# A change to a kernel

A Trainium2 kernel in Tile. Each change is traced through the code before it is run; then its result is given, and at the end why.

## The inputs

From the reference program:

~~~python
kernel_name = 'mk_adj_ffn_d2_adj_256_032f1b'
~~~

The reference program's inputs, by name, type and shape:

~~~text
x: float32 [128, 64, 256]
adj: int32 [128, 64, 64]
L0_gnn_W: float32 [256, 256]
L0_gnn_a: float32 [512, 1]
L0_ffn_router_w: float32 [8, 256]
L0_ffn_w1: float32 [8, 256, 256]
L0_ffn_b1: float32 [8, 256]
L0_ffn_w2: float32 [8, 256, 256]
L0_ffn_b2: float32 [8, 256]
L1_gnn_W: float32 [256, 256]
L1_gnn_a: float32 [512, 1]
L1_ffn_Wg: float32 [256, 8]
L1_ffn_bg: float32 [8]
L1_ffn_bias: float32 [8]
L1_ffn_W1: float32 [8, 256, 512]
L1_ffn_b1: float32 [8, 512]
L1_ffn_W2: float32 [8, 512, 256]
L1_ffn_b2: float32 [8, 256]
~~~

## The kernel

This version passes the check below. Lines that stand in the diff are not repeated here, as marked.

~~~python
from contextlib import ExitStack
# ... lines 2 to 14 stand in the diff
KD = D // P
E = 8
# ... lines 17 to 24 stand in the diff
    tc: tile.TileContext,
    x: bass.AP,
    adj: bass.AP,
    gnn_w: list,
    gnn_a: list,
    router: list,
    w1: list,
    b1: list,
    w2: list,
    b2: list,
    bg: bass.AP,
    gbias: bass.AP,
# ... lines 37 to 84 stand in the diff
                nc.tensor.transpose(
                    pt[:, k * P : (k + 1) * P], gw[l][:, k, o * P : (o + 1) * P], ident
                )
            nc.vector.tensor_copy(wt[:, o, :], pt)
        for k in range(KD):
            pa = ps_c.tile([P, 2], F32, tag="c", name=f"pa{l}_{k}")
            for o in range(KD):
                nc.tensor.matmul(
                    pa,
                    lhsT=wt[:, o, k * P : (k + 1) * P],
                    rhs=av[:, o, :],
# ... lines 96 to 206 stand in the diff
                    lhsT=xt[:, k, t * P : (t + 1) * P],
                    rhs=gw[l][:, k, :],
                    start=(k == 0),
                    stop=(k == KD - 1),
                )
            if t % 2 == 0:
# ... lines 213 to 253 stand in the diff
                nc.tensor.matmul(
                    po[:, j, :],
                    lhsT=pT[:, 2 * h + j, :],
                    rhs=wh[:, 2 * h + j, 0:D],
# ... lines 258 to 276 stand in the diff
                nc.tensor.matmul(
                    pl[:, t, :],
                    lhsT=tT[:, k, t * P : (t + 1) * P],
                    rhs=rw[l][:, k, :],
                    start=(k == 0),
                    stop=(k == KD - 1),
                )
# ... lines 284 to 409 stand in the diff
    from concourse.bass_utils import run_bass_kernel_spmd as _run
    a = {n: _np.ascontiguousarray(v) for n, v in inputs.items()}
    def laid(v):
        return _np.ascontiguousarray(v)
    def scores(v):
        return laid(v.reshape(2, KD, P).transpose(2, 1, 0))
    def hidden(v):
        return laid(v.reshape(E, -1, P).transpose(2, 0, 1))
    nc = _bacc.Bacc("TRN2", target_bir_lowering=False, num_devices=1)
    arrays = {}
    def given(name, v):
        arrays[f"in_{name}_dram"] = v
        return nc.dram_tensor(
            f"in_{name}_dram", v.shape, mybir.dt.from_np(v.dtype), kind="ExternalInput"
        ).ap()
    n, g, d = a["x"].shape
    args = [
        given("x", a["x"].reshape(n * g, d)),
        given("adj", a["adj"].reshape(n * g, g)),
        [given(f"gnn_w{l}", a[f"L{l}_gnn_W"]) for l in range(2)],
        [given(f"gnn_a{l}", scores(a[f"L{l}_gnn_a"])) for l in range(2)],
        [given("router0", laid(a["L0_ffn_router_w"].T)), given("router1", a["L1_ffn_Wg"])],
        [given("w1_0", a["L0_ffn_w1"]), given("w1_1", a["L1_ffn_W1"])],
        [given("b1_0", hidden(a["L0_ffn_b1"])), given("b1_1", hidden(a["L1_ffn_b1"]))],
        [given("w2_0", a["L0_ffn_w2"]), given("w2_1", a["L1_ffn_W2"])],
        [given("b2_0", a["L0_ffn_b2"]), given("b2_1", a["L1_ffn_b2"])],
        given("bg", a["L1_ffn_bg"]),
        given("bias", a["L1_ffn_bias"]),
    ]
    out = nc.dram_tensor("out_dram", (n * g, d), F32, kind="ExternalOutput").ap()
    with tile.TileContext(nc) as tc:
        adj_ffn_kernel(tc, *args, out)
    r = _run(nc, [arrays], core_ids=[0])
    return r.results[0]["out_dram"].reshape(n, g, d)
~~~

## The check

Each version is built for the chip and then run in the instruction-level simulator with its race detector on. The run must end, and the outputs must be finite and agree with the reference within bounds. A version can fail by a data race, a semaphore race, a deadlock, NaN or inf, wrong values, a read of memory that it has not written, or a refusal by the build. The simulator fills memory that was never written with NaN and refuses most reads of bytes that still belong to an earlier tile. Tile gives a tile its slot at its first write; tiles of one tag take their slots in the order in which the code first writes them, while other ready work may be reordered; a deadlock over slots is found when the kernel is built. The race detector takes semaphore waits and drains, with what follows from them, as order. Queue order serves between TensorE's matmuls and transposes, except in the row-tile case below; on another engine it does not order a compute instruction's write after an earlier compute instruction's read, whatever the distance. It also counts as data races, when nothing orders them, two engines on one PSUM bank and 32-partition quadrant, reads included; two matmuls from different row tiles of one tiling mode into one bank and quadrant; and two Pool instructions in which different Q7 cores both read or both write the same 16 partitions, the cores being counted from each operand's start partition. A wait on an engine's compute instruction covers its earlier compute instructions. Most reads of SBUF or PSUM bytes last written under another tensor's name are refused, padding included.

## Change 1, to the kernel above

~~~diff
--- before.py
+++ after.py
@@ -2,13 +2,14 @@
 import concourse.bass as bass
 import concourse.tile as tile
 from concourse import mybir
-from concourse.masks import make_identity
+from concourse.masks import make_identity, make_upper_triangular
 from concourse._compat import with_exitstack
 F32 = mybir.dt.float32
 I32 = mybir.dt.int32
 AF = mybir.ActivationFunctionType
 ALU = mybir.AluOpType
 AX = mybir.AxisListType
+SP = mybir.EngineType.SP
 P = 128
 NG = 64
 D = 256
@@ -17,8 +18,13 @@
 TT = 4
 TB = TT * P
 NEG_BIG = 9000000000000000.0
+POS_BIG = 1e38
 LN_EPS = 1e-5
 ALPHA = 0.2
+SL = 256
+ST = SL // P
+ROW = D + 2
+META = D
 @with_exitstack
 def adj_ffn_kernel(
     ctx: ExitStack,
@@ -37,48 +43,86 @@
     out: bass.AP,
 ):
     nc = tc.nc
-    NB = x.shape[0] // TB
+    N = x.shape[0]
+    NT = N // P
+    NB = N // TB
+    CAP = N + SL
+    NS = 2 * N // SL + E - 1
+    DUMP = 2 * N
     HC = [w.shape[2] // P for w in w1]
+    O2 = [KD * h * P for h in HC]
+    OB2 = [o + h * D for o, h in zip(O2, HC)]
+    OB1 = [o + D for o in OB2]
+    WC = [o + h for o, h in zip(OB1, HC)]
     const = ctx.enter_context(tc.tile_pool(name="const", bufs=1))
-    xpool = ctx.enter_context(tc.tile_pool(name="xpool", bufs=4))
-    mpool = ctx.enter_context(tc.tile_pool(name="mpool", bufs=3))
     work = ctx.enter_context(tc.tile_pool(name="work", bufs=2))
     small = ctx.enter_context(tc.tile_pool(name="small", bufs=2))
-    hpool = ctx.enter_context(tc.tile_pool(name="hpool", bufs=2))
-    ps_c = ctx.enter_context(tc.tile_pool(name="ps_c", bufs=3, space=bass.MemoryType.PSUM))
-    ps_h = ctx.enter_context(tc.tile_pool(name="ps_h", bufs=3, space=bass.MemoryType.PSUM))
-    ps_y = ctx.enter_context(tc.tile_pool(name="ps_y", bufs=2, space=bass.MemoryType.PSUM))
+    slot = ctx.enter_context(tc.tile_pool(name="slot", bufs=2))
+    ps_c = ctx.enter_context(tc.tile_pool(name="ps_c", bufs=4, space=bass.MemoryType.PSUM))
+    ps_s = ctx.enter_context(tc.tile_pool(name="ps_s", bufs=1, space=bass.MemoryType.PSUM))
     x_t = x.rearrange("(b t p) d -> b p t d", t=TT, p=P)
     adj_t = adj.rearrange("(b t p) j -> b p t j", t=TT, p=P)
     out_t = out.rearrange("(b t p) d -> b p t d", t=TT, p=P)
-    def load_block(b):
-        xb = xpool.tile([P, TT, D], F32, tag="xb", name=f"xb_{b}")
-        nc.sync.dma_start(out=xb, in_=x_t[b])
-        ai = work.tile([P, TT, NG], I32, tag="adj", name=f"adj_{b}")
-        nc.sync.dma_start(out=ai, in_=adj_t[b])
-        return xb, ai
-    first = load_block(0)
+    def dram(name, shape):
+        return nc.dram_tensor(name, shape, F32, kind="Internal").ap()
+    lists = [dram(f"lists{l}", (E * CAP + E * SL, ROW)) for l in range(2)]
+    res = [dram(f"res{l}", (2 * N + SL, D)) for l in range(2)]
+    xres = [dram(f"xres{l}", (N, D)) for l in range(2)]
+    wcat = [dram(f"wcat{l}", (E, P, WC[l])) for l in range(2)]
+    res_t = [r[0 : 2 * N, :].rearrange("(b t p k) d -> b p t (k d)", t=TT, p=P, k=2) for r in res]
+    xres_t = [r.rearrange("(b t p) d -> b p t d", t=TT, p=P) for r in xres]
     ident = const.tile([P, P], F32, name="ident")
     make_identity(nc, ident)
-    eps = const.tile([P, 1], F32, name="eps")
-    nc.gpsimd.memset(eps, LN_EPS)
+    imod = const.tile([P, NG], F32, name="imod")
+    nc.gpsimd.tensor_tensor(imod, ident[:, 0:NG], ident[:, NG : 2 * NG], ALU.add)
+    same = const.tile([P, P], F32, name="same")
+    nc.gpsimd.memset(same, 0.0)
+    for g in range(2):
+        r = slice(g * NG, (g + 1) * NG)
+        nc.gpsimd.memset(same[r, r], 1.0)
+    before = const.tile([P, P], F32, name="before")
+    make_upper_triangular(nc, before, 1.0, diag=False)
+    ones = const.tile([P, P], F32, name="ones")
+    nc.gpsimd.memset(ones, 1.0)
+    nhalf = const.tile([P, TT], F32, name="nhalf")
+    nc.gpsimd.memset(nhalf, -0.5)
     order = const.tile([P, E], F32, name="order")
+    eidx = const.tile([P, E], F32, name="eidx")
+    start = const.tile([P, E], F32, name="start")
+    upto = const.tile([P, E, E], F32, name="upto")
+    nc.gpsimd.memset(upto, 0.0)
     for e in range(E):
         nc.gpsimd.memset(order[:, e : e + 1], float(E - e))
-    p_bd = [const.tile([P, TT, P], F32, name=f"p_bd{i}") for i in range(2)]
-    for t in p_bd:
+        nc.gpsimd.memset(eidx[:, e : e + 1], float(e))
+        nc.gpsimd.memset(start[:, e : e + 1], float(e * CAP))
+        nc.gpsimd.memset(upto[:, e, 0 : e + 1], 1.0)
+    def counted(name, shape, pattern, base, mult):
+        ti = const.tile(shape, I32, name=f"{name}_i")
+        nc.gpsimd.iota(ti, pattern=pattern, base=base, channel_multiplier=mult)
+        t = const.tile(shape, F32, name=name)
+        nc.vector.tensor_copy(t, ti)
+        return t
+    token2 = counted("token2", [P, NT], [[2 * P, NT]], 0, 2)
+    steps = counted("steps", [P, N // SL], [[SL, N // SL]], 0, 0)
+    snum = counted("snum", [P, NS], [[1, NS]], 0, 0)
+    pad = const.tile([P, ST, ROW], F32, name="pad")
+    nc.gpsimd.memset(pad, 0.0)
+    padm = counted("padm", [P, ST], [[P, ST]], DUMP - 1, 1)
+    nc.vector.tensor_copy(pad[:, :, META : META + 1], padm.unsqueeze(2))
+    nc.gpsimd.memset(pad[:, :, META + 1 : META + 2], -1.0)
+    padrow = counted("padrow", [P, ST], [[P, ST]], 0, 1)
+    pT_bd = [const.tile([P, TT, P], F32, name=f"pT_bd{i}") for i in range(2)]
+    for t in pT_bd:
         nc.gpsimd.memset(t, 0.0)
     gw = []
-    ga2 = []
     for l in range(2):
-        gw.append(const.tile([P, KD, D + 1], F32, name=f"gw{l}"))
-        ga2.append(const.tile([P, KD, P], F32, name=f"ga2_{l}"))
+        gw.append(const.tile([P, KD, D + 2], F32, name=f"gw{l}"))
         av = const.tile([P, KD, 2], F32, name=f"av{l}")
         nc.sync.dma_start(
             out=gw[l][:, :, 0:D], in_=gnn_w[l].rearrange("(k p) f -> p k f", p=P)
         )
         nc.sync.dma_start(out=av, in_=gnn_a[l])
-        wt = work.tile([P, KD, D], F32, tag="wh", name=f"wt{l}", bufs=1)
+        wt = work.tile([P, KD, D], F32, tag="xt", name=f"wt{l}")
         for o in range(KD):
             pt = ps_c.tile([P, D], F32, tag="c", name=f"pwt{l}_{o}")
             for k in range(KD):
@@ -96,111 +140,85 @@
                     start=(o == 0),
                     stop=(o == KD - 1),
                 )
-            wa = const.tile([P, 2], F32, name=f"wa{l}_{k}")
-            nc.vector.tensor_copy(wa, pa)
-            nc.vector.tensor_copy(gw[l][:, k, D : D + 1], wa[:, 0:1])
-            nc.vector.tensor_copy(ga2[l][:, k, :], wa[:, 1:2].to_broadcast([P, P]))
-    rw, b1s, b2s, w1s, w2s = [], [], [], [], []
+            nc.vector.tensor_copy(gw[l][:, k, D : D + 2], pa)
+    rw = []
     for l in range(2):
         t = const.tile([P, KD, E], F32, name=f"rw{l}")
-        nc.gpsimd.dma_start(out=t, in_=router[l].rearrange("(k p) e -> p k e", p=P))
+        nc.sync.dma_start(out=t, in_=router[l].rearrange("(k p) e -> p k e", p=P))
         rw.append(t)
-        t = const.tile([E, D], F32, name=f"b2_{l}")
-        nc.gpsimd.dma_start(out=t, in_=b2[l])
-        b2s.append(t)
-        t = const.tile([P, E, HC[l]], F32, name=f"b1_{l}")
-        nc.gpsimd.dma_start(out=t, in_=b1[l])
-        b1s.append(t)
-        w1s.append([])
-        w2s.append([])
+    gb2 = const.tile([P, 2, E], F32, name="gb2")
+    nc.sync.dma_start(out=gb2[:, 0, :], in_=bg.partition_broadcast(P))
+    nc.sync.dma_start(out=gb2[:, 1, :], in_=gbias.partition_broadcast(P))
+    def gather_weights(l):
+        q = nc.scalar
         for e in range(E):
-            t = const.tile([P, KD, HC[l] * P], F32, name=f"w1_{l}_{e}")
-            nc.gpsimd.dma_start(out=t, in_=w1[l][e].rearrange("(k p) f -> p k f", p=P))
-            w1s[l].append(t)
-            t = const.tile([P, HC[l], D], F32, name=f"w2_{l}_{e}")
-            nc.gpsimd.dma_start(out=t, in_=w2[l][e].rearrange("(k p) f -> p k f", p=P))
-            w2s[l].append(t)
-    gate_bias = const.tile([P, 2, E], F32, name="gate_bias")
-    nc.gpsimd.dma_start(out=gate_bias[:, 0, :], in_=bg.partition_broadcast(P))
-    nc.gpsimd.dma_start(out=gate_bias[:, 1, :], in_=gbias.partition_broadcast(P))
-    def mask_of(b, ai):
-        m = mpool.tile([P, TT, NG], F32, tag="m", name=f"m_{b}")
-        nc.vector.tensor_scalar(m, ai, 0.0, None, ALU.is_gt)
-        neg = mpool.tile([P, TT, NG], F32, tag="neg", name=f"neg_{b}")
-        nc.vector.tensor_scalar(neg, m, 1.0, NEG_BIG, ALU.subtract, ALU.mult)
-        return m, neg
-    def layernorm(xb, tag, name):
+            q.dma_start(
+                out=wcat[l][e, :, 0 : O2[l]].rearrange("p (k f) -> p k f", k=KD),
+                in_=w1[l][e].rearrange("(k p) f -> p k f", p=P),
+            )
+            q.dma_start(
+                out=wcat[l][e, :, O2[l] : OB2[l]].rearrange("p (k f) -> p k f", k=HC[l]),
+                in_=w2[l][e].rearrange("(k p) f -> p k f", p=P),
+            )
+        tb = work.tile([P, E, D], F32, tag="b2", name=f"tb{l}", bufs=1)
+        q.dma_start(
+            out=tb,
+            in_=b2[l].rearrange("e d -> (e d)").partition_broadcast(P).rearrange(
+                "p (e d) -> p e d", e=E
+            ),
+        )
+        if l == 0:
+            nc.vector.tensor_scalar(tb, tb, -1.0, None, ALU.add)
+        q.dma_start(out=wcat[l][:, :, OB2[l] : OB1[l]].rearrange("e p d -> p e d"), in_=tb)
+        t1 = work.tile([P, E, HC[l]], F32, tag="b1", name=f"t1_{l}")
+        q.dma_start(out=t1, in_=b1[l])
+        with nc.allow_non_contiguous_dma(reason="a few words of bias"):
+            q.dma_start(out=wcat[l][:, :, OB1[l] : WC[l]].rearrange("e p f -> p e f"), in_=t1)
+    def mask_of(b):
+        ai = work.tile([P, TT, NG], I32, tag="adj", name=f"adj_{b}")
+        nc.sync.dma_start(out=ai, in_=adj_t[b])
+        m = work.tile([P, TT, NG], F32, tag="cap", name=f"cap_{b}")
+        nc.gpsimd.tensor_scalar(m, ai, 0.0, POS_BIG, ALU.is_gt, ALU.mult)
+        nc.gpsimd.tensor_scalar(m, m, NEG_BIG, None, ALU.subtract)
+        return m
+    def layernorm(xb, outs, name):
         st = small.tile([P, TT, 6], F32, tag="st", name=f"st_{name}")
         mv = small.tile([P, TT, 2], F32, tag="mv", name=f"mv_{name}")
         for t in range(TT):
             nc.vector.bn_stats(st[:, t, :], xb[:, t, :])
             nc.vector.bn_aggr(mv[:, t, :], st[:, t, :])
-        sd = small.tile([P, TT], F32, tag="sd", name=f"sd_{name}")
-        nc.scalar.activation(sd, mv[:, :, 1], AF.Sqrt, bias=eps)
+        ve = small.tile([P, TT], F32, tag="ve", name=f"ve_{name}")
+        nc.vector.tensor_scalar(ve, mv[:, :, 1], LN_EPS, None, ALU.add)
         rs = small.tile([P, TT], F32, tag="rs", name=f"rs_{name}")
-        nc.vector.reciprocal(rs, sd)
-        xn = work.tile([P, TT, D], F32, tag=tag, name=f"xn_{name}", bufs=1)
-        for t in range(TT):
-            nc.vector.tensor_scalar(
-                xn[:, t, :],
-                xb[:, t, :],
-                mv[:, t, 0:1],
-                rs[:, t : t + 1],
-                ALU.subtract,
-                ALU.mult,
-            )
-        return xn
-    def transposed(xn, tag, name, bufs=1):
-        xt = work.tile([P, KD, TB], F32, tag=tag, name=f"xt_{name}", bufs=bufs)
+        nc.gpsimd.tensor_tensor(rs, ve, nhalf, ALU.pow)
+        nb = small.tile([P, TT], F32, tag="nb", name=f"nb_{name}")
+        nc.vector.scalar_tensor_tensor(nb, mv[:, :, 0], -1.0, rs, ALU.mult, ALU.mult)
+        for t in range(TT):
+            nc.scalar.activation(
+                outs(t), xb[:, t, :], AF.Identity, bias=nb[:, t : t + 1], scale=rs[:, t : t + 1]
+            )
+    def transposed(src, tag, name):
+        xt = work.tile([P, KD, TB], F32, tag=tag, name=f"xt_{name}")
         for k in range(KD):
             pt = ps_c.tile([P, TB], F32, tag="c", name=f"pt_{name}_{k}")
             for t in range(TT):
                 nc.tensor.transpose(
-                    pt[:, t * P : (t + 1) * P], xn[:, t, k * P : (k + 1) * P], ident
+                    pt[:, t * P : (t + 1) * P], src[:, t, k * P : (k + 1) * P], ident
                 )
             if k % 2 == 0:
                 nc.vector.tensor_copy(xt[:, k, :], pt)
             else:
                 nc.scalar.copy(xt[:, k, :], pt)
         return xt
-    def largest(lg, name):
-        mx = small.tile([P, TT], F32, tag="mx", name=f"mx_{name}", bufs=4)
-        nc.vector.tensor_reduce(mx, lg, AX.X, ALU.max)
-        eq = small.tile([P, TT, E], F32, tag="eq", name=f"eq_{name}")
-        nc.vector.tensor_tensor(
-            eq, lg, mx.unsqueeze(2).to_broadcast([P, TT, E]), ALU.is_equal
-        )
-        nc.vector.tensor_tensor(
-            eq, eq, order.unsqueeze(1).to_broadcast([P, TT, E]), ALU.mult
-        )
-        mo = small.tile([P, TT], F32, tag="mo", name=f"mo_{name}")
-        nc.vector.tensor_reduce(mo, eq, AX.X, ALU.max)
-        oh = small.tile([P, TT, E], F32, tag="oh", name=f"oh_{name}", bufs=4)
-        nc.vector.tensor_tensor(
-            oh, eq, mo.unsqueeze(2).to_broadcast([P, TT, E]), ALU.is_equal
-        )
-        return mx, oh
-    def attend(l, b, xb, mask):
+    def attend(l, b, xb, xs):
         name = f"g{l}_{b}"
-        m, neg = mask
-        xn = layernorm(xb, "xn", name)
-        yield
+        m = mask_of(b)
+        xn = work.tile([P, TT, D], F32, tag="xn", name=f"xn_{name}")
+        layernorm(xs, lambda t: xn[:, t, :], name)
         xt = transposed(xn, "xt", name)
-        yield
-        ps2 = ps_c.tile([P, TT, P], F32, tag="c", name=f"ps2_{name}")
-        for k in range(KD):
-            nc.tensor.matmul(
-                ps2.rearrange("p t j -> p (t j)"),
-                lhsT=ga2[l][:, k, :],
-                rhs=xt[:, k, :],
-                start=(k == 0),
-                stop=(k == KD - 1),
-            )
-        s2 = work.tile([P, TT, P], F32, tag="s2", name=f"s2_{name}")
-        nc.scalar.copy(s2, ps2)
-        wh = work.tile([P, TT, D + 1], F32, tag="wh", name=f"wh_{name}", bufs=1)
-        for t in range(TT):
-            pw = ps_c.tile([P, D + 1], F32, tag="c", name=f"pw_{name}_{t}")
+        wh = work.tile([P, TT, D + 2], F32, tag="wh", name=f"wh_{name}")
+        for t in range(TT):
+            pw = ps_c.tile([P, D + 2], F32, tag="c", name=f"pw_{name}_{t}")
             for k in range(KD):
                 nc.tensor.matmul(
                     pw,
@@ -213,41 +231,46 @@
                 nc.vector.tensor_copy(wh[:, t, :], pw)
             else:
                 nc.scalar.copy(wh[:, t, :], pw)
-            if t % 2 == 1:
-                yield
+        sm2 = work.tile([P, TT, NG], F32, tag="sm2", name=f"sm2_{name}")
+        nc.gpsimd.tensor_tensor(
+            sm2,
+            imod.unsqueeze(1).to_broadcast([P, TT, NG]),
+            wh[:, :, D + 1 : D + 2].to_broadcast([P, TT, NG]),
+            ALU.mult,
+        )
+        pe = ps_c.tile([P, TT, NG], F32, tag="c", name=f"pe_{name}")
+        nc.tensor.matmul(pe, lhsT=same, rhs=sm2, start=True, stop=False)
+        nc.tensor.matmul(
+            pe,
+            lhsT=ident,
+            rhs=wh[:, :, D : D + 1].to_broadcast([P, TT, NG]),
+            start=False,
+            stop=True,
+        )
         ee = work.tile([P, TT, NG], F32, tag="ee", name=f"ee_{name}")
-        for g in range(2):
-            r = slice(g * NG, (g + 1) * NG)
-            nc.vector.tensor_tensor(
-                ee[r], s2[r, :, r], wh[r, :, D : D + 1].to_broadcast([NG, TT, NG]), ALU.add
-            )
         if l == 1:
+            nc.scalar.copy(ee, pe)
             nc.vector.scalar_tensor_tensor(ee, ee, ALPHA, ee, ALU.mult, ALU.max)
-        nc.vector.tensor_tensor(ee, ee, m, ALU.mult)
-        nc.vector.tensor_tensor(ee, ee, neg, ALU.add)
+            nc.vector.tensor_tensor(ee, ee, m, ALU.min)
+        else:
+            nc.vector.tensor_tensor(ee, pe, m, ALU.min)
         mx = small.tile([P, TT], F32, tag="emx", name=f"emx_{name}")
-        nc.vector.tensor_reduce(mx, ee, AX.X, ALU.max)
-        nc.vector.tensor_tensor(
-            ee, ee, mx.unsqueeze(2).to_broadcast([P, TT, NG]), ALU.subtract
-        )
-        nc.scalar.activation(ee, ee, AF.Exp)
+        nc.vector.tensor_reduce(mx, ee, AX.X, ALU.max, negate=True)
         sm = small.tile([P, TT], F32, tag="esm", name=f"esm_{name}")
-        nc.vector.tensor_reduce(sm, ee, AX.X, ALU.add)
-        nc.vector.reciprocal(sm, sm)
-        pb = p_bd[l]
-        for g in range(2):
-            r = slice(g * NG, (g + 1) * NG)
-            nc.vector.tensor_tensor(
-                pb[r, :, r], ee[r], sm[r].unsqueeze(2).to_broadcast([NG, TT, NG]), ALU.mult
-            )
-        yield
-        yield
-        pp = ps_c.tile([P, TT, P], F32, tag="c", name=f"pp_{name}")
-        for t in range(TT):
-            nc.tensor.transpose(pp[:, t, :], pb[:, t, :], ident)
-        pT = work.tile([P, TT, P], F32, tag="s2", name=f"pT_{name}")
-        nc.vector.tensor_copy(pT, pp)
-        yield
+        for t in range(TT):
+            nc.scalar.activation(
+                ee[:, t, :], ee[:, t, :], AF.Exp, bias=mx[:, t : t + 1],
+                accum_out=sm[:, t : t + 1],
+            )
+        rc = small.tile([P, TT], F32, tag="erc", name=f"erc_{name}")
+        nc.vector.reciprocal(rc, sm)
+        nc.vector.tensor_tensor(ee, ee, rc.unsqueeze(2).to_broadcast([P, TT, NG]), ALU.mult)
+        pp = ps_c.tile([NG, TT, P], F32, tag="c", name=f"pp_{name}")
+        for t in range(TT):
+            nc.tensor.transpose(pp[:, t, :], ee[:, t, :], ident)
+        pT = pT_bd[b % 2]
+        nc.vector.tensor_copy(pT[0:NG, :, 0:NG], pp[:, :, 0:NG])
+        nc.scalar.copy(pT[NG:P, :, NG:P], pp[:, :, NG:P])
         for h in range(TT // 2):
             po = ps_c.tile([P, 2, D], F32, tag="c", name=f"po_{name}_{h}")
             for j in range(2):
@@ -258,19 +281,41 @@
                     start=True,
                     stop=True,
                 )
-            xh = xb[:, 2 * h : 2 * h + 2, :]
+            r = slice(2 * h, 2 * h + 2)
             ex = work.tile([P, 2, D], F32, tag="ex", name=f"ex_{name}_{h}")
-            nc.vector.tensor_scalar(ex, po, 0.0, None, ALU.min)
-            nc.vector.scalar_tensor_tensor(xh, po, 0.0, xh, ALU.max, ALU.add)
-            nc.scalar.activation(ex, ex, AF.Exp)
-            nc.vector.scalar_tensor_tensor(xh, ex, -1.0, xh, ALU.add, ALU.add)
-        yield
-    def route(l, b, xb, got):
+            nc.scalar.activation(ex, po, AF.Exp)
+            nc.vector.scalar_tensor_tensor(xb[:, r, :], po, 0.0, xs[:, r, :], ALU.max, ALU.add)
+            nc.vector.scalar_tensor_tensor(
+                xb[:, r, :], ex, 1.0, xb[:, r, :], ALU.min, ALU.add
+            )
+    def largest(lg, name):
+        mx = small.tile([P, TT], F32, tag="mx", name=f"mx_{name}", bufs=4)
+        nc.vector.tensor_reduce(mx, lg, AX.X, ALU.max)
+        eq = small.tile([P, TT, E], F32, tag="eq", name=f"eq_{name}")
+        nc.vector.tensor_tensor(
+            eq, lg, mx.unsqueeze(2).to_broadcast([P, TT, E]), ALU.is_equal
+        )
+        nc.vector.tensor_tensor(
+            eq, eq, order.unsqueeze(1).to_broadcast([P, TT, E]), ALU.mult
+        )
+        mo = small.tile([P, TT], F32, tag="mo", name=f"mo_{name}", bufs=4)
+        nc.vector.tensor_reduce(mo, eq, AX.X, ALU.max)
+        oh = small.tile([P, TT, E], F32, tag="oh", name=f"oh_{name}", bufs=4)
+        nc.vector.tensor_tensor(
+            oh, eq, mo.unsqueeze(2).to_broadcast([P, TT, E]), ALU.is_equal
+        )
+        return mx, mo, oh
+    cs = [const.tile([P, NT, 2], F32, name=f"cs{l}") for l in range(2)]
+    base = [start, start]
+    scatters = {}
+    def unordered(group, ins, keep=()):
+        tc.declare_no_dep(ins.ins, group=group, reason="rows of different tokens")
+        tc.add_to_no_dep_group(group, ins.ins)
+    def route(l, b, xb):
         name = f"r{l}_{b}"
-        tn = layernorm(xb, "xn", name)
-        yield
-        tT = transposed(tn, f"tT{l}", name, bufs=2)
-        yield
+        tn = work.tile([P, TT, ROW], F32, tag="tn", name=f"tn_{name}")
+        layernorm(xb, lambda t: tn[:, t, 0:D], name)
+        tT = transposed(tn, "tT", name)
         pl = ps_c.tile([P, TT, E], F32, tag="c", name=f"pl_{name}")
         for t in range(TT):
             for k in range(KD):
@@ -284,126 +329,237 @@
         lg = small.tile([P, TT, E], F32, tag="lg", name=f"lg_{name}")
         if l == 0:
             nc.vector.tensor_copy(lg, pl)
+            nc.gpsimd.tensor_tensor(xb, xb, tn[:, :, 0:D], ALU.add)
         else:
-            nc.vector.tensor_tensor(
-                lg, pl, gate_bias[:, 0:1, :].to_broadcast([P, TT, E]), ALU.add
-            )
-            nc.vector.tensor_tensor(
-                lg, lg, gate_bias[:, 1:2, :].to_broadcast([P, TT, E]), ALU.add
-            )
-        m1, oh1 = largest(lg, f"{name}a")
+            nc.vector.tensor_tensor(lg, pl, gb2[:, 0:1, :].to_broadcast([P, TT, E]), ALU.add)
+            nc.vector.tensor_tensor(lg, lg, gb2[:, 1:2, :].to_broadcast([P, TT, E]), ALU.add)
+        nc.sync.dma_start(out=xres_t[l][b], in_=xb)
+        m1, o1, oh1 = largest(lg, f"{name}a")
         l2 = small.tile([P, TT, E], F32, tag="l2", name=f"l2_{name}")
         nc.vector.scalar_tensor_tensor(l2, oh1, -1e30, lg, ALU.mult, ALU.add)
-        m2, oh2 = largest(l2, f"{name}b")
+        m2, o2, oh2 = largest(l2, f"{name}b")
+        mm = small.tile([P, TT, E], F32, tag="mm", name=f"mm_{name}")
+        nc.vector.tensor_tensor(mm, oh1, oh2, ALU.add)
+        pn = ps_c.tile([P, 2, TT * E], F32, tag="c", name=f"pn_{name}")
+        mf = mm.rearrange("p t e -> p (t e)")
+        nc.tensor.matmul(pn[:, 0, :], lhsT=before, rhs=mf, start=True, stop=True)
+        nc.tensor.matmul(pn[:, 1, :], lhsT=ones, rhs=mf, start=True, stop=True)
+        at = small.tile([P, TT + 1, E], F32, tag="at", name=f"at_{name}")
+        nc.vector.tensor_copy(at[:, 0, :], base[l])
+        for t in range(TT):
+            nc.vector.tensor_tensor(
+                at[:, t + 1, :], at[:, t, :], pn[:, 1, t * E : (t + 1) * E], ALU.add
+            )
+        base[l] = at[:, TT, :]
+        ps = small.tile([P, TT, E], F32, tag="ps", name=f"ps_{name}")
+        nc.vector.tensor_tensor(
+            ps, pn[:, 0, :].rearrange("p (t e) -> p t e", e=E), at[:, 0:TT, :], ALU.add
+        )
+        pos = small.tile([P, 2, TT], F32, tag="pos", name=f"pos_{name}")
+        for k, oh in enumerate((oh1, oh2)):
+            nc.vector.tensor_tensor(oh, oh, ps, ALU.mult)
+            nc.vector.tensor_reduce(pos[:, k, :], oh, AX.X, ALU.add)
+        ix = small.tile([P, 2, TT], I32, tag="ix", name=f"ix_{name}")
+        nc.vector.tensor_copy(ix, pos)
+        r = slice(b * TT, (b + 1) * TT)
+        nc.vector.tensor_copy(tn[:, :, META : META + 1], token2[:, r].unsqueeze(2))
+        nc.vector.tensor_scalar(
+            tn[:, :, META + 1 : META + 2], o1.unsqueeze(2), -1.0, float(E), ALU.mult, ALU.add
+        )
+        for t in range(TT):
+            for k in range(2):
+                ins = nc.gpsimd.indirect_dma_start(
+                    out=lists[l],
+                    out_offset=bass.IndirectOffsetOnAxis(ap=ix[:, k, t : t + 1], axis=0),
+                    in_=tn[:, t, :],
+                    in_offset=None,
+                )
+                unordered(f"lists{l}", ins)
         q = small.tile([P, TT], F32, tag="q", name=f"q_{name}")
         nc.vector.tensor_tensor(q, m2, m1, ALU.subtract)
         nc.scalar.activation(q, q, AF.Exp)
         c1 = small.tile([P, TT], F32, tag="c1", name=f"c1_{name}")
         nc.vector.tensor_scalar(c1, q, 1.0, None, ALU.add)
         nc.vector.reciprocal(c1, c1)
-        nc.vector.tensor_tensor(q, q, c1, ALU.mult)
-        cb = small.tile([P, TT, E], F32, tag=f"cb{l}", name=f"cb_{name}")
-        nc.vector.tensor_tensor(
-            cb, oh1, c1.unsqueeze(2).to_broadcast([P, TT, E]), ALU.mult
-        )
-        nc.vector.tensor_tensor(
-            oh2, oh2, q.unsqueeze(2).to_broadcast([P, TT, E]), ALU.mult
-        )
-        nc.vector.tensor_tensor(cb, cb, oh2, ALU.add)
-        if l == 0:
-            nc.vector.tensor_tensor(xb, xb, tn, ALU.add)
-        yield
-        yield
-        pc = ps_c.tile([E, TT, P], F32, tag="c", name=f"pc_{name}")
-        for t in range(TT):
-            nc.tensor.transpose(pc[:, t, :], cb[:, t, :], ident)
-        cT = work.tile([E, TT, P], F32, tag="cT", name=f"cT_{name}")
-        nc.vector.tensor_copy(cT, pc)
-        yield
-        for h in range(TT // 2):
-            pb = ps_c.tile([P, 2, D], F32, tag="c", name=f"pb_{name}_{h}")
+        nc.vector.tensor_copy(cs[l][:, r, 0:1], c1.unsqueeze(2))
+        nc.vector.tensor_tensor(cs[l][:, r, 1:2], q.unsqueeze(2), c1.unsqueeze(2), ALU.mult)
+    def plan(l):
+        b = base[l]
+        for h in range(ST):
+            pr = small.tile([P, E], F32, tag="pr", name=f"pr{l}_{h}")
+            nc.vector.tensor_tensor(
+                pr, b, padrow[:, h : h + 1].to_broadcast([P, E]), ALU.add
+            )
+            pi = small.tile([P, E], I32, tag="pi", name=f"pi{l}_{h}")
+            nc.vector.tensor_copy(pi, pr)
+            for e in range(E):
+                ins = nc.gpsimd.indirect_dma_start(
+                    out=lists[l],
+                    out_offset=bass.IndirectOffsetOnAxis(ap=pi[:, e : e + 1], axis=0),
+                    in_=pad[:, h, :],
+                    in_offset=None,
+                )
+                unordered(f"lists{l}", ins)
+        n = small.tile([P, E], F32, tag="n", name=f"n{l}")
+        nc.vector.tensor_tensor(n, b, start, ALU.subtract)
+        K = N // SL
+        gt = work.tile([P, E, K], F32, tag="gt", name=f"gt{l}", bufs=1)
+        nc.vector.tensor_tensor(
+            gt,
+            n.unsqueeze(2).to_broadcast([P, E, K]),
+            steps.unsqueeze(1).to_broadcast([P, E, K]),
+            ALU.is_gt,
+        )
+        ns = small.tile([P, E], F32, tag="ns", name=f"ns{l}")
+        nc.vector.tensor_reduce(ns, gt, AX.X, ALU.add)
+        cu = small.tile([P, E, E], F32, tag="cu", name=f"cu{l}")
+        nc.vector.tensor_tensor(cu, upto, ns.unsqueeze(1).to_broadcast([P, E, E]), ALU.mult)
+        cum = small.tile([P, E], F32, tag="cum", name=f"cum{l}")
+        nc.vector.tensor_reduce(cum, cu, AX.X, ALU.add)
+        ge = work.tile([P, NS, E], F32, tag="ge", name=f"ge{l}", bufs=1)
+        nc.vector.tensor_tensor(
+            ge,
+            cum.unsqueeze(1).to_broadcast([P, NS, E]),
+            snum.unsqueeze(2).to_broadcast([P, NS, E]),
+            ALU.is_le,
+        )
+        es = const.tile([P, NS], F32, name=f"es{l}")
+        nc.vector.tensor_reduce(es, ge, AX.X, ALU.add)
+        nc.vector.tensor_tensor(ge, ge, ns.unsqueeze(1).to_broadcast([P, NS, E]), ALU.mult)
+        us = small.tile([P, NS], F32, tag="us", name=f"us{l}")
+        nc.vector.tensor_reduce(us, ge, AX.X, ALU.add)
+        nc.vector.tensor_tensor(us, snum, us, ALU.subtract)
+        un = small.tile([P, NS], F32, tag="un", name=f"un{l}")
+        nc.vector.scalar_tensor_tensor(un, es, float(CAP // SL), us, ALU.mult, ALU.add)
+        tab = const.tile([P, 2, NS], I32, name=f"tab{l}")
+        nc.vector.tensor_copy(tab[:, 0, :], un)
+        nc.vector.tensor_scalar(tab[:, 1, :], es, float(E - 1), None, ALU.min)
+        return es, tab
+    def run_slot(l, s, es, tab):
+        name = f"s{l}_{s}"
+        func = AF.Gelu if l == 0 else AF.Relu
+        u = nc.values_load(
+            tab[0:1, 0, s : s + 1], engines=[SP], min_val=0, max_val=(E * CAP + E * SL) // SL - 1,
+            skip_runtime_bounds_check_because="the plan's units are within the lists",
+        )
+        e = nc.values_load(
+            tab[0:1, 1, s : s + 1], engines=[SP], min_val=0, max_val=E - 1,
+            skip_runtime_bounds_check_because="the plan's experts are below E",
+        )
+        wc = slot.tile([P, WC[l]], F32, tag="wc", name=f"wc_{name}", bufs=3)
+        nc.sync.dma_start(
+            out=wc, in_=wcat[l][bass.ds(e, 1), :, :].rearrange("o p f -> (o p) f")
+        )
+        xg = slot.tile([P, ST, ROW], F32, tag="xg", name=f"xg_{name}", bufs=3)
+        nc.sync.dma_start(
+            out=xg, in_=lists[l][bass.ds(u * SL, SL), :].rearrange("(t p) d -> p t d", p=P)
+        )
+        to = slot.tile([P, ST], I32, tag="to", name=f"to_{name}", bufs=3)
+        nc.vector.scalar_tensor_tensor(
+            to,
+            xg[:, :, META + 1],
+            es[:, s : s + 1],
+            xg[:, :, META],
+            ALU.not_equal,
+            ALU.add,
+        )
+        px = ps_s.tile([P, KD, SL], F32, tag="px", name=f"px_{name}")
+        for k in range(KD):
+            for t in range(ST):
+                nc.tensor.transpose(
+                    px[:, k, t * P : (t + 1) * P], xg[:, t, k * P : (k + 1) * P], ident
+                )
+        xT = slot.tile([P, KD, SL], F32, tag="xT", name=f"xT_{name}")
+        nc.vector.tensor_copy(xT, px)
+        hT = slot.tile([P, HC[l], SL], F32, tag="hT", name=f"hT_{name}")
+        for f in range(0, HC[l], 2):
+            ph = ps_s.tile([P, 2, SL], F32, tag="ph", name=f"ph_{name}_{f}", bufs=2)
             for j in range(2):
-                nc.tensor.matmul(
-                    pb[:, j, :], lhsT=cT[:, 2 * h + j, :], rhs=b2s[l], start=True, stop=True
-                )
-            xh = xb[:, 2 * h : 2 * h + 2, :]
-            nc.vector.tensor_tensor(xh, pb, xh, ALU.add)
-        got.append((tT, cb))
-        yield
-    def experts(l, b, xb, got):
-        tT, cb = got
-        func = AF.Gelu if l == 0 else AF.Relu
-        def first_product(e, hT):
-            for f in range(HC[l]):
-                ph = ps_h.tile([P, TB], F32, tag="h", name=f"ph{l}_{b}_{e}_{f}")
                 for k in range(KD):
+                    o = k * HC[l] * P + (f + j) * P
                     nc.tensor.matmul(
-                        ph,
-                        lhsT=w1s[l][e][:, k, f * P : (f + 1) * P],
-                        rhs=tT[:, k, :],
+                        ph[:, j, :],
+                        lhsT=wc[:, o : o + P],
+                        rhs=xT[:, k, :],
                         start=(k == 0),
                         stop=(k == KD - 1),
                     )
-                nc.scalar.activation(hT[:, f, :], ph, func, bias=b1s[l][:, e, f : f + 1])
-                yield
-        def second_product(e, hT):
-            for t in range(TT):
-                py = ps_y.tile([P, D], F32, tag="y", name=f"py{l}_{b}_{e}_{t}")
-                for f in range(HC[l]):
-                    nc.tensor.matmul(
-                        py,
-                        lhsT=hT[:, f, t * P : (t + 1) * P],
-                        rhs=w2s[l][e][:, f, :],
-                        start=(f == 0),
-                        stop=(f == HC[l] - 1),
-                    )
+                nc.scalar.activation(
+                    hT[:, f + j, :], ph[:, j, :], func,
+                    bias=wc[:, OB1[l] + f + j : OB1[l] + f + j + 1],
+                )
+        py = ps_s.tile([P, ST, D], F32, tag="py", name=f"py_{name}")
+        for t in range(ST):
+            for f in range(HC[l]):
+                nc.tensor.matmul(
+                    py[:, t, :],
+                    lhsT=hT[:, f, t * P : (t + 1) * P],
+                    rhs=wc[:, O2[l] + f * D : O2[l] + (f + 1) * D],
+                    start=(f == 0),
+                    stop=(f == HC[l] - 1),
+                )
+        ys = slot.tile([P, ST, D], F32, tag="ys", name=f"ys_{name}", bufs=3)
+        nc.vector.tensor_tensor(
+            ys, py, wc[:, OB2[l] : OB1[l]].unsqueeze(1).to_broadcast([P, ST, D]), ALU.add
+        )
+        for t in range(ST):
+            ins = nc.gpsimd.indirect_dma_start(
+                out=res[l],
+                out_offset=bass.IndirectOffsetOnAxis(ap=to[:, t : t + 1], axis=0),
+                in_=ys[:, t, :],
+                in_offset=None,
+            )
+            unordered(f"res{l}", ins)
+    def combined(l, b):
+        xb = work.tile([P, TT, D], F32, tag="xs", name=f"xc{l}_{b}")
+        nc.sync.dma_start(out=xb, in_=xres_t[l][b])
+        yb = work.tile([P, TT, 2 * D], F32, tag="yb", name=f"yb{l}_{b}")
+        nc.sync.dma_start(out=yb, in_=res_t[l][b])
+        for t in range(TT):
+            for k in range(2):
                 nc.vector.scalar_tensor_tensor(
-                    xb[:, t, :], py, cb[:, t, e : e + 1], xb[:, t, :], ALU.mult, ALU.add
-                )
-                yield
-        before = None
-        for e in range(E):
-            hT = hpool.tile([P, HC[l], TB], F32, tag=f"hT{l}", name=f"hT{l}_{b}_{e}")
-            yield from first_product(e, hT)
-            if before is not None:
-                yield from second_product(*before)
-            before = (e, hT)
-        yield from second_product(*before)
-        if l == 1:
-            nc.sync.dma_start(out=out_t[b], in_=xb)
-    def both(body, chain):
-        body, chain = iter(body), iter(chain)
-        going = True
-        while going:
-            going = False
-            for it in (body, body, chain):
-                for _ in it:
-                    going = True
-                    break
-    blocks = {}
-    def start_block(b):
-        xb, ai = first if b == 0 else load_block(b)
-        blocks[b] = {"xb": xb, "ai": ai, 0: [], 1: []}
-    def chain(l, b):
-        if b >= NB or b < 0:
-            return
-        s = blocks[b]
-        if l == 0:
-            s["mask"] = mask_of(b, s["ai"])
-        yield from attend(l, b, s["xb"], s["mask"])
-        yield from route(l, b, s["xb"], s[l])
-    def body(l, b):
-        if b >= NB or b < 0:
-            return
-        s = blocks[b]
-        yield from experts(l, b, s["xb"], s[l][0])
-    start_block(0)
-    both(body(0, -1), chain(0, 0))
-    for i in range(NB + 1):
-        if i + 1 < NB:
-            start_block(i + 1)
-        both(body(0, i), chain(0, i + 1))
-        both(body(1, i - 1), chain(1, i))
+                    xb[:, t, :],
+                    yb[:, t, k * D : (k + 1) * D],
+                    cs[l][:, b * TT + t, k : k + 1],
+                    xb[:, t, :],
+                    ALU.mult,
+                    ALU.add,
+                )
+        return xb
+    for e in range(E):
+        u = e * ST
+        nc.sync.dma_start(
+            out=lists[0][E * CAP + e * SL : E * CAP + (e + 1) * SL, :].rearrange(
+                "(t p) d -> p t d", p=P
+            ),
+            in_=pad,
+        )
+        nc.sync.dma_start(
+            out=lists[1][E * CAP + e * SL : E * CAP + (e + 1) * SL, :].rearrange(
+                "(t p) d -> p t d", p=P
+            ),
+            in_=pad,
+        )
+    gather_weights(0)
+    gather_weights(1)
+    for l in range(2):
+        for b in range(NB):
+            xb = work.tile([P, TT, D], F32, tag="xb", name=f"xb{l}_{b}")
+            if l == 0:
+                xl = work.tile([P, TT, D], F32, tag="xs", name=f"xl_{b}")
+                nc.sync.dma_start(out=xl, in_=x_t[b])
+                xs = work.tile([P, TT, D], F32, tag="xs1", name=f"xs_{b}")
+                nc.gpsimd.tensor_scalar(xs, xl, 1.0, None, ALU.subtract)
+            else:
+                xs = combined(0, b)
+            attend(l, b, xb, xs)
+            route(l, b, xb)
+        es, tab = plan(l)
+        for s in range(NS):
+            run_slot(l, s, es, tab)
+    for b in range(NB):
+        xb = combined(1, b)
+        nc.sync.dma_start(out=out_t[b], in_=xb)
 def kernel(**inputs):
     import numpy as _np
     import concourse.bacc as _bacc
~~~

### Trace

1. The diff, in order.
 - Constants: `SL = 256`, `ST = 2`, `ROW = 258`, `META = 256`, `DUMP = 2 * N`, `NS = 2 * N // SL + E - 1`, and column offsets `O2`, `OB2`, `OB1`, `WC`.
 - Pools: `ps_c` has 4 banks. `ps_s` has tags `px` (1), `ph` (2) and `py` (1). New SBUF pool `slot`.
 - Internal DRAM: `lists`, `res`, `xres`, `wcat`.
 - Constants on Pool: `imod`, `same`, `before`, `ones`, `upto`, `pad`, the iota tables and `pT_bd`.
 - `gw` widens to D + 2. Weights move to DRAM by the scalar queue.
 - `mask_of`, `layernorm` and `attend` are rewritten.
 - `route` now scatters token rows into `lists`. `plan` pads the lists and builds `tab`.
 - `run_slot` loads by register, computes one expert on 256 rows and scatters into `res`. `combined` reads back.
 - The generators give way to plain loops.

2. PSUM space. `px` is [128, 2, 256] fp32, 2 KiB per partition, one bank. `ph` is the same with two buffers, and `py` takes one bank. That makes 4 + 1 + 2 + 1 = 8 banks. The widest `ps_c` tiles, `pt`, `po` and `pp`, hold 512 fp32, one bank each. It fits exactly.

3. SBUF. The old resident experts, 16 KiB per hidden chunk and layer, are gone. The rotating work tiles are mostly about 4 KiB doubled, with `yb` 8 KiB doubled and `b2` 8 KiB single. With four hidden chunks `wc` has 2308 columns, about 9 KiB, tripled. HC stands in no printed line, and the exact total is not formed here, but nothing printed points to an overflow.

4. Attention values. Is `xs = x - 1` harmless? Layer norm ignores the shift, and `max(po, 0) + xs + min(exp(po), 1)` equals x + elu(po). For layer 1, `tb` is reduced by 1 at l = 0 and the two gates sum to 1, so `combined(0, b)` also delivers the sum minus 1. The mask gives 1e38 where adj > 0 and -9e15 elsewhere, so `ALU.min` does the masking. The shift closes on the gate sum.

5. Scores. `same` against `imod * s2` gives out[i, t, j] = s2 of member j of i's group. The identity matmul adds s1. Both are one accumulation group with `start=True` then `stop=True`. `pp` [64, 4, 128] goes into the two diagonal blocks of `pT`, and the off-diagonal blocks keep the memset zero. DVE and ACT both read `pp`'s bank, but Tile orders two engines on one bank within a tensor.

6. Pool memsets. `memset(same, 0.0)` covers partitions 0 to 127 and `memset(same[64:128, 64:128], 1.0)` starts at 64. By the check's core count, core 0 writes partitions 64 to 79 in the second and core 4 in the first. The Trainium skill's GPSIMD page says consecutive Pool instructions are no barrier between cores. The two touch the same tile as a write after a write, which Tile tracks. Whether it emits a wait on the same engine is not printed, so a small risk stays.

7. Positions. `before` counts earlier partitions and `ones` counts totals. `pn[:, 1, :]` starts in the same bank after `pn[:, 0, :]` has finished; per the Trainium skill's PSUM page `first_mm` clears bits, not data, so the first result survives. `at[:, 0, :]` takes the base, and steps t = 0 to 3 add totals. `base[l]` is a slice of the last `at`, which has two buffers: block b + 1 copies it at once, and `plan` reads the last one. Positions are unique per expert and bounded by `CAP = N + SL`.

8. Slots and written bytes. `ns` counts the steps below n, that is ceil(n / 256). A used slot reads rows 0 to 256·ns - 1 of its expert; `plan` pads 256 rows after n, so all are written. Unused slots have es = 8 and unit 8·CAP/SL + (s - used). At least 2N/SL slots are used, so at most 7 are unused, inside the 8·SL prefilled rows. `combined` reads rows 2·token and 2·token + 1; `to` adds 0 or 1 as the first expert matches. Every row below 2N is written once. Reads of unwritten DRAM close here.

9. Slot tiles. `wc`, `xg`, `to` and `ys` rotate by 3, and `xT` and `hT` by 2, all first written in slot order. No later slot's write is needed by an earlier one, so no cycle over slots appears. `es` and `tab` are constants per layer.

10. Padding rows in `res`. Do two scatters name the same row? `padm` is DUMP - 1 + 128·h + p with marker -1, so `not_equal` adds 1 and a pad goes to rows 2N to 2N + 255. Within one slot fewer than 256 pads, or exactly 256 in a tail slot, carry distinct numbers. Across slots the same numbers recur: every expert's partial last slot, and every unused slot, writes from the same 256 rows.

11. What orders those writes? `unordered(f"res{l}", ins)` declares no dependency among the group, with the reason "rows of different tokens". That reason does not hold for dump rows. Slot s + 3 is ordered behind slot s, since its `ys` write needs the scatter done. Slots s and s + 1 have no such chain: their `ys` and `to` are different buffers. The Trainium skill's DMA page says two DMAs through the same engine are not ordered for completion, and that only the completion semaphore gives order.

12. Does an adjacent pair occur? NS exceeds 2N/SL by 7, while eight partial slots add about four on typical counts, so around three unused slots stand next to each other at the tail. Each writes all of rows 2N to 2N + 255: t = 0 of slot NS - 2 and t = 0 of slot NS - 1 both hit 2N to 2N + 127. The scatters into `lists` share the same declaration, but their rows are truly distinct.

13. Weighing. Values, spaces and initialisation close. The riskiest place is the pair of tail scatters into `res` with the dependency declared away. The dump rows are never read, so values would survive; only the race detector can object, if it resolves scatter rows or treats `res` as a whole. If it takes the Pool queue's DMA writes as ordered, the version passes. A DRAM data race is the likelier first failure, with considerable doubt.

Verdict before the run: it fails with a data race (chance of passing: 47 in 100).

### Result

The version failed with a data race.

~~~text
RaceCondition: Single-core race (core 0)
WRITE(res0) without proper synchronization with prior op WRITE(res0) that updates DMASW7_49 to 560, but this WRITE only waited on DMASW7_49 >= 544. Both are SDMA packets (numbered per (queue, engine) ring, over the whole run, in the order their producers registered them): prior is packet #279 on SWDGE queue 0 (qPoolDynamic) engine 0; current is packet #280 on SWDGE queue 0 (qPoolDynamic) engine 0: same ring (engine 0), but no packet from #279 up to (not including) #280 carries DMB or WB, and a bit on the later packet itself orders nothing before it. Remedy: DMB or WB on the earlier packet (or  [cut]
Prior Instruction I-6588 :  PL DMACopy wait:S[DMASW7_49]>=544 out=[dt.float32@res0_set:[[256, 16640], [1, 256]]] in=[dt.float32@ys_s0_67_6581_set+256:[[512, 128], [1, 256]], dt.int32@to_s0_67_6559_set+1:[[2, 128], [1, 1]], R[Pool_last_index_6586]] queue=qPoolDynamic mode=Copy oob_is_err=True cce_op=AluOpType.bypass single_packet=False ant_dge_precooked=False  update:S[DMASW7_49]+=16
Current Instruction I-6625 :  PL DMACopy wait:S[DVE_49]>=1266 out=[dt.float32@res0_set:[[256, 16640], [1, 256]]] in=[dt.float32@ys_s0_68_6621_set:[[512, 128], [1, 256]], dt.int32@to_s0_68_6599_set:[[2, 128], [1, 1]], R[Pool_last_index_6623]] queue=qPoolDynamic mode=Copy oob_is_err=True cce_op=AluOpType.bypass single_packet=False ant_dge_precooked=False  update:S[DMASW0_49]+=16
~~~

## Trying a fix

Steps 10 to 12 found it: `res0` is written by I-6588 (slot 67, t = 1) and I-6625 (slot 68, t = 0), which waits only on DVE_49. `unordered` removed the order that shared dump rows need. Rows distinct per slot keep that declaration sound.

~~~diff
--- before.py
+++ after.py
@@ -67,5 +67,5 @@
         return nc.dram_tensor(name, shape, F32, kind="Internal").ap()
     lists = [dram(f"lists{l}", (E * CAP + E * SL, ROW)) for l in range(2)]
-    res = [dram(f"res{l}", (2 * N + SL, D)) for l in range(2)]
+    res = [dram(f"res{l}", (2 * N + NS * SL, D)) for l in range(2)]
     xres = [dram(f"xres{l}", (N, D)) for l in range(2)]
     wcat = [dram(f"wcat{l}", (E, P, WC[l])) for l in range(2)]
@@ -455,4 +455,10 @@
             out=xg, in_=lists[l][bass.ds(u * SL, SL), :].rearrange("(t p) d -> p t d", p=P)
         )
+        dp = slot.tile([P, ST], F32, tag="dp", name=f"dp_{name}")
+        nc.vector.tensor_scalar(
+            dp, xg[:, :, META + 1], 0.0, float(-s * SL), ALU.min, ALU.mult
+        )
+        dm = slot.tile([P, ST], F32, tag="dm", name=f"dm_{name}")
+        nc.vector.tensor_tensor(dm, dp, xg[:, :, META], ALU.add)
         to = slot.tile([P, ST], I32, tag="to", name=f"to_{name}", bufs=3)
         nc.vector.scalar_tensor_tensor(
@@ -460,5 +466,5 @@
             xg[:, :, META + 1],
             es[:, s : s + 1],
-            xg[:, :, META],
+            dm,
             ALU.not_equal,
             ALU.add,
~~~

Marker -1 adds s * SL, real markers add zero, so slot s owns dump rows from 2N + s * SL and no two scatters share a row. With N = 8192 and NS = 71, `res` has 34560 rows, exact in fp32. The two small tiles add little SBUF and die at `to`. A hidden fault may remain, in the reads by `combined` or in layer 1, which this run never reached. Chance of passing: 80 in 100.

The patched version passed the check.

The pass confirms that dump rows of their own per slot end the race in `res0`, and that layer 1 and `combined` hid no further fault that the check finds; the patched version was not run on a chip. It cures the fault and adds no wait between scatters of different slots. It gives up the small shared dump area: each `res` grows to 34560 rows, and every slot gains two short Vector instructions. The scatters into `lists` needed no mending.

## Why change 1 failed

The deciding rule, in the message and on the Trainium skill's DMA page: a write after an earlier write in one ring is not ordered without a barrier or a completion wait. Before the change no expert result went through DRAM: the Vector engine added each one into `xb` in SBUF. `res_t` reads rows 0 to 2N - 1 alone, so whichever dump write lands last is never seen, and only the checker objects. A chip was not run.

The trace in hindsight. Steps 10 to 12 decided it, and they hold. Step 12's example, t = 0 of the last two slots (69 and 70), is a real overlap, but the reported pair comes earlier. In two unused slots t = 1 of the first and t = 0 of the second name different dump rows, so by the printed padding slot 67 is a partial last slot: its pads start again at number 0 behind its tokens, and some in t = 1 name rows that slot 68 writes in t = 0. Its estimate of about three unused slots rested on guessed token counts; it would fit slots 68, 69 and 70. The result settles step 13's doubt: the checker does not take the Pool queue's DMA writes as ordered. The patched version keeps `unordered` on distinct rows, so the declaration alone was not the fault. Step 6 left open whether a wait stands between the memsets of `same`; the patched version has the same lines and passed. Step 3 is false where it says that HC stands in no printed line: the diff prints `HC = [w.shape[2] // P for w in w1]`, and the printed shapes of `L0_ffn_w1` and `L1_ffn_W1` give its values, 2 and 4.

To carry over. Where a change declares scatters independent because they write rows of different tokens, compute the destinations of the padding rows too, across neighbouring slots whose buffers do not chain them.
